# A change to a kernel

A Trainium2 kernel in raw Bass. Each change is traced through the code before it is run; then its result is given, and at the end why.

## The inputs

From the reference program:

~~~python
kernel_name = 'mk_conv_seq_d2_conv_nchw512_d00502'
_drawn_inputs = setup_inputs
def setup_inputs(seed: int = 0):
    np.random.seed(seed)
    _w = jnp.asarray
    def _rec_inputs():
        import jax
        import jax.numpy as jnp
        _gk = jax.random.key(seed)
        x = -9.26e-05 + 0.9999 * jax.random.normal(jax.random.fold_in(_gk, 1), (8, 512, 96, 96), jnp.float32)
        return x
    x = _rec_inputs()
    def _L0_conv_setup():
        import jax, jax.numpy as jnp
        import numpy as np
        N, C, H, W = (8, 512, 96, 96)
        CQK = C // 8
        NEG = -1e+30
        key = jax.random.key(seed)
        ks = jax.random.split(key, 8)
        s = 0.02
        return {'x': jax.random.normal(ks[0], (N, C, H, W), dtype=jnp.float32), 'wq': jax.random.normal(ks[1], (CQK, C), dtype=jnp.float32) * s, 'bq': jax.random.normal(ks[2], (CQK,), dtype=jnp.float32) * s, 'wk': jax.random.normal(ks[3], (CQK, C), dtype=jnp.float32) * s, 'bk': jax.random.normal(ks[4], (CQK,), dtype=jnp.float32) * s, 'wv': jax.random.normal(ks[5], (C, C), dtype=jnp.float32) * s, 'bv': jax.random.normal(ks[6], (C,), dtype=jnp.float32) * s, 'gamma': jnp.float32(0.5)}
    _L0_conv_all = _L0_conv_setup()
    _L0_conv_in = {k: v for k, v in _L0_conv_all.items() if k in ('wq', 'bq', 'wk', 'bk', 'wv', 'bv', 'gamma', )}
    del _L0_conv_all
    def _L1_conv_setup():
        import jax, jax.numpy as jnp
        import numpy as np
        import jax.scipy.linalg as jsl
        EPS = 0.001
        GROUP_SIZE = 16
        key = jax.random.key(seed)
        x = jax.random.normal(key, (32, 512, 56, 56), dtype=jnp.float32)
        return {'x': x}
    _L1_conv_all = _L1_conv_setup()
    _L1_conv_in = {k: v for k, v in _L1_conv_all.items() if k in ()}
    del _L1_conv_all
    return {
        "x": x,
        "L0_conv_wq": _L0_conv_in["wq"],
        "L0_conv_bq": _L0_conv_in["bq"],
        "L0_conv_wk": _L0_conv_in["wk"],
        "L0_conv_bk": _L0_conv_in["bk"],
        "L0_conv_wv": _L0_conv_in["wv"],
        "L0_conv_bv": _L0_conv_in["bv"],
        "L0_conv_gamma": _L0_conv_in["gamma"],
    }
def setup_inputs(seed=0):
    import zlib
    import numpy as np
    out = dict(_drawn_inputs(seed))
    spreads = {}
    factors = {'L0_conv_bq': 8.0, 'L0_conv_bk': 8.0, 'L0_conv_bv': 8.0}
    for name, (base, spread) in spreads.items():
        noise = np.random.default_rng([zlib.crc32(name.encode()), seed]).standard_normal(out[name].shape)
        drawn = base * np.exp(spread * noise) if base else spread * noise
        out[name] = jnp.asarray(drawn.astype(out[name].dtype))
    for name, factor in factors.items():
        out[name] = (out[name] * factor).astype(out[name].dtype)
    return out
~~~

## The kernel

This version passes the check below. Parts that the changes do not touch are left out, as marked.

~~~python
from contextlib import ExitStack
import numpy as np
import concourse.bass as bass
from concourse import mybir
def criss_cross_whitening_kernel(nc, x, wq_t, bq, wk_t, bk, wv_t, bv, gamma, out):
    F32 = mybir.dt.float32
    F16 = mybir.dt.float16
    F32R = mybir.dt.float32r
    ALU = mybir.AluOpType
    ACT = mybir.ActivationFunctionType
    AX = mybir.AxisListType
    N, C, H, W = x.shape
    P = 128
    HW = H * W
    D = wq_t.shape[1]
    KC = C // P
    TP = 256
    NT = HW // TP
    SUB = TP // P
    TQ = 384
    NQ = HW // TQ
    QS = 6
    R = 8
    NG = H // R
    LS = 128
    RT = 4
    NTR = 2 * H // RT
    TB = 512
    NB = HW // TB
    SB = TB // P
    GS, EPS = 16, 0.001
    GROUPS = C // GS
    BPC = P // GS
    GC = 2 * P + 2
    HALF_TOP = 2.0 ** 15
    ATT_UP = 2.0 ** 14
    QP = 6
    PX = HW // QP
    assert NG % QP == 0 and NG // 4 == 3 and NG % 6 == 0 and NQ % QS == 0 and NB % 3 == 0 and NG % 3 == 0
    assert H == W and NT % 6 == 0 and NB % 2 == 0 and NG % 4 == 0 and H % R == 0 and KC % 2 == 0
    PAIR_A = NT
    PAIR_USES = PAIR_A + KC * 2 * NG
    PAIR_READY = KC * 2 * NG
    LINES = 2 * NG
    BANK_G = NTR
    BANK_USES = BANK_G + KC * NB
    UNITS = SUB * NT
    E_FIRST = 2
    C_SPLIT = E_FIRST + QP - 2
    C_FIRST = C_SPLIT + QP
    S_TILE = C_FIRST + QP + 2
    F_TILE = S_TILE + 2
    T_FIRST = F_TILE + 1
    TPT = 4
    X_AHEAD = 2
    R_LOAD = S_TILE
    R_BIAS = R_LOAD + 3
    Y_PIECE = 3 * TB
    YP = HW // Y_PIECE
    TURN_AT, GRAM_AT = 1, 4
    VS = 6
    RES = {cc * 2 * NG + 3 * p + TURN_AT + 3 + VS: (cc + 1, p) for cc in range(1, KC - 1) for p in range(YP)}
    assert GRAM_AT + NB <= 2 * NG and 2 * NG % VS == 0
    assert T_FIRST + NTR // TPT == NT - 1 and NTR % TPT == 0 and R_BIAS + 2 * YP < NT and NG // QP == SUB
    BIASED = KC * YP
    def first_group(t):
        if E_FIRST <= t < E_FIRST + QP:
            return (t - E_FIRST) * 2
        if C_FIRST <= t < C_FIRST + QP:
            return NG + (t - C_FIRST) * 2
        return None
    SMALL = 6
    CHAIN0 = 5
    BOUNDS = 14
    x_px = x.rearrange("n (k p) h w -> n p k (h w)", p=P)
    out_px = out.rearrange("n (k p) h w -> n k p (h w)", p=P)
    v_dram = nc.dram_tensor("v_dram", [N, KC, HW, 2, P], F16)
    y_dram = nc.dram_tensor("y_dram", [N, KC, P, HW], F32)
    v_rows = v_dram[:, :, :, :, :].rearrange("n k (y x) h c -> n k x y (h c)", x=W)
    v_cols = v_dram[:, :, :, :, :].rearrange("n k (y x) h c -> n k y x (h c)", x=W)
    v_tile = v_dram[:, :, :, :, :].rearrange("n k (q s) h c -> n q k (s h c)", s=SUB)
    gram_dram = nc.dram_tensor("gram_dram", [C, GC], F32)
    wmat_dram = nc.dram_tensor("wmat_dram", [GROUPS, GS, GS], F32)
    wbias_dram = nc.dram_tensor("wbias_dram", [GROUPS, GS], F32)
    ctx = ExitStack()
    with ctx:
        def sb(name, shape):
            return ctx.enter_context(nc.sbuf_tensor(name, shape, F32))
        def sem(name):
            return ctx.enter_context(nc.semaphore(name))
# ... lines 91 to 93 left out
        wv_hi = ctx.enter_context(nc.sbuf_tensor("wv_hi", [P, KC, C], F32R))
        wv_lo = ctx.enter_context(nc.sbuf_tensor("wv_lo", [P, KC, C], F32R))
        xt = sb("xt", [P, 2, KC, TP])
        xs = ctx.enter_context(nc.sbuf_tensor("xs", [P, 2, 2, KC, P], F32R))
        vbuf = ctx.enter_context(nc.sbuf_tensor("vbuf", [P, 2 * R * 2 * P], F16))
        ytr = ctx.enter_context(nc.sbuf_tensor("ytr", [P, 2, SB, GC], F16))
        pbuf = sb("pbuf", [P, 2 * RT * H])
        pstage = pbuf[0:H, :].rearrange("p (v r i) -> p v r i", v=2, r=RT)
        ytr_slots = [ytr[:, 0, :, :], ytr[:, 1, :, :],
                     pbuf[:, :].bitcast(F16)[:, 0:SB * GC].rearrange("p (s c) -> p s c", s=SB)]
# ... lines 104 to 114 left out
        vin = [place[:, u, :].rearrange("p (r c) -> p r c", r=R) for place in (xt_halves, xs_halves, vbuf_halves) for u in range(2)]
# ... lines 116 to 126 left out
        def row_piece(part, i):
            return part[:, i * PX:(i + 1) * PX]
        def col_piece(part, i):
            return part[:, i * R * H:(i + 1) * R * H].rearrange("p (l j) -> p l j", j=H)
        def qk_line(part, l):
            return part[0:D, l * H:(l + 1) * H]
        att_lines = att[0:H, :, :].rearrange("p o (l i) -> p (o l) i", i=H)
        att_parts = att[0:H, :, :].bitcast(F16).rearrange("p o (l h i) -> p (o l) h i", h=2, i=H)
        att4 = att[0:H, :, :].rearrange("p o (l i) -> p o l i", i=H)
        acc4 = qk[:, :, :].rearrange("p u (y x) -> p u y x", x=W)
# ... lines 137 to 142 left out
        v_up, v_down, y_up, y_down, y_down2, x_top, v_top, y_top, x_col = (cst[:, i:i + 1] for i in range(12, 21))
        qk_up, e_down, qk_top = (cst[:, i:i + 1] for i in range(21, 24))
        wqk_norm, bqk_sum = cst[:, 24:25], cst[:, 25:26]
        pair = ctx.enter_context(nc.psum_tensor("pair", [P, 2, 2, 512], F32))
        bank = ctx.enter_context(nc.psum_tensor("bank", [P, 2, 512], F32))
        misc = ctx.enter_context(nc.psum_tensor("misc", [P, 2, 512], F32))
        gram_ps, stat_ps = misc[:, 0, :], misc[:, 1, :]
        def as_lines(two_banks):
            return two_banks.rearrange("p b (r i) -> p (b r) i", i=LS)[:, :, 0:H]
        agg_lines = [as_lines(pair[:, v, :, :]) for v in range(2)]
        e_lines = [as_lines(bank[:, :, :]), as_lines(misc[:, :, :])]
        turn_ps = [bank[:, 0, :], bank[:, 1, :], stat_ps[:, :]]
        consts_loaded = sem("consts_loaded")
        consts_made = sem("consts_made")
        weights_scaled = sem("weights_scaled")
# ... lines 158 to 164 left out
        pair_ready = sem("pair_ready")
        pair_free = sem("pair_free")
# ... lines 167 to 175 left out
        bank_free = sem("bank_free")
# ... lines 177 to 183 left out
        biased = sem("biased")
        v_stored = [sem(f"v_stored{u}") for u in range(2)]
        v_loaded = [sem(f"v_loaded{u}") for u in range(VS)]
        group_max = sem("group_max")
        exp_done = sem("exp_done")
        masked = sem("masked")
        sums_done = sem("sums_done")
# ... lines 191 to 212 left out
        FT = 2304
        FN = HW // FT
        FB = 384
        HFB = FT // FB // 2
        TPN = KC * FN
        FS = 4
        KEPT = 2 * FN
        TILES = N * KC * FN
# ... lines 221 to 241 left out
        def place(i):
            if i < KEPT:
                return N - 1, KC - 2 + i // FN, i % FN
            return (i - KEPT) // TPN, (i - KEPT) % TPN // FN, i % FN
        block = ctx.enter_context(nc.Block())
        @block.sync
        def _(sp):
# ... lines 249 to 256 left out
            for n in range(0, N):
                def load_x(t):
                    sp.dma_start(xt[:, t % 2, :, :], x_px[n, :, :, t * TP:(t + 1) * TP]).then_inc(x_loaded[t % 2], 16)
                for u in range(QS):
                    sp.wait_ge(pair_free, n * PAIR_USES + 2)
                    sp.dma_start(xq[:, u, :, :], x_px[n, :, :, u * TQ:(u + 1) * TQ]).then_inc(xq_loaded[u], 16)
                for a, b in ((1, 2), (2, NQ // QS)):
# ... lines 264 to 268 left out
                    if a == 1:
                        for t in range(X_AHEAD):
                            load_x(t)
                def load_residual(cc, p):
                    if cc < 2:
                        sp.wait_ge(lines_ready, n * LINES + LINES)
                    else:
                        sp.wait_ge(bank_ready, n * BANK_USES + (BANK_G + (cc - 2) * NB + p * 3 + 5))
                        sp.wait_ge(y_stored[cc % 2][p], n * (KC // 2 * 16) + 32)
                    sp.dma_start(qk[:, cc % 2, p * Y_PIECE:(p + 1) * Y_PIECE],
                                 x_px[n, :, cc, p * Y_PIECE:(p + 1) * Y_PIECE]).then_inc(acc_loaded[cc % 2][p], 16)
                for t in range(X_AHEAD, NT):
                    sp.wait_ge(xs_lo, n * UNITS + (t - 1) * SUB)
                    load_x(t)
                    if 0 <= t - R_LOAD < 2 * YP:
                        load_residual(*divmod(t - R_LOAD, YP))
                def load_v(a):
                    cc, g = divmod(a, 2 * NG)
                    if a >= VS:
                        sp.wait_ge(pair_ready, n * PAIR_READY + (a - VS + 1))
                    elif a == 2:
                        sp.wait_ge(unit_read, n * UNITS + (UNITS + 4))
                    elif a == 4:
                        for u in range(2):
                            sp.wait_ge(v_stored[u], n * (8 * NT) + (8 * NT + 16))
                    lines = (v_rows, v_cols)[g // NG][n, cc, :, g % NG * R:(g % NG + 1) * R, :]
                    sp.dma_start(vin[a % VS][0:H, :, :], lines).then_inc(v_loaded[a % VS], 16)
                sp.wait_ge(xs_lo, n * UNITS + UNITS)
                for u in range(2):
                    sp.wait_ge(v_stored[u], n * (8 * NT) + (160 + 16))
                for a in range(KC * 2 * NG):
                    load_v(a)
                    if a in RES:
                        load_residual(*RES[a])
            def load_y(n, cc, f):
                sp.dma_start(fy[:, f, :], y_dram[n, cc, :, f * FT:(f + 1) * FT]).then_inc(fy_loaded[f], 16)
            sp.wait_ge(pair_free, N * PAIR_USES + 2)
            for u in range(2):
                for p in range(YP):
# ... lines 308 to 342 left out
        def _(pool):
            pool.memset(ident[:, :], 1.0).then_inc(consts_made, 1)
            pool.memset(gram_sb[:, :, :], 0.0).then_inc(consts_made, 1)
            pool.memset(ones_sq, 1.0).then_inc(consts_made, 1)
            pool.memset(ones_row[:, :], 1.0).then_inc(consts_made, 1)
            pool.memset(off_diag[:, :], 1.0).then_inc(consts_made, 1)
            pool.wait_ge(consts_made, 5)
            pool.affine_select(out=ident[:, :], in_=ident[:, :], compare_op=ALU.is_equal, fill=0.0, base=0,
                               pattern=[[-1, P]], channel_multiplier=1).then_inc(consts_made, 1)
            pool.affine_select(out=off_diag[:, :], in_=off_diag[:, :], compare_op=ALU.not_equal, fill=0.0, base=0,
                               pattern=[[-1, H]], channel_multiplier=1).then_inc(consts_made, 1)
            pool.wait_ge(consts_made, 7)
            for n in range(0, N):
                def low_part(t, q):
                    pool.wait_ge(xs_hi, n * UNITS + t * SUB + (q + 1))
                    pool.tensor_tensor(xs[:, q, 1, :, :], xt[:, t % 2, :, q::SUB], xs[:, q, 0, :, :].bitcast(F32),
                                       ALU.subtract).then_inc(xs_lo, 1)
                def mask(g):
                    pool.wait_ge(exp_done, n * LINES + (NG + g + 1))
                    cols = att4[:, 1, g * R:(g + 1) * R, :]
                    pool.tensor_tensor(cols, cols, off_diag[:, :].unsqueeze(1).broadcast_to([H, R, H]), ALU.mult).then_inc(masked, 1)
                def stage(i):
                    if i < 2:
                        pool.wait_ge(factors, n * 2 + 2)
                    else:
                        pool.wait_ge(bank_ready, n * BANK_USES + (i - 1 + 2))
                    l = i * RT
                    pool.tensor_tensor(pstage[:, i % 2, :, :], att_lines[:, l:l + RT, :],
                                       factor[:, l:l + RT].unsqueeze(2).broadcast_to([H, RT, H]),
                                       ALU.mult).then_inc(staged, 1)
                for q in range(SUB):
                    low_part(0, q)
                for t in range(NT):
                    e, late = first_group(t), first_group(t - 1)
                    i = (t - T_FIRST) * TPT
                    if late is not None and late >= NG:
                        mask(late + 1 - NG)
                    if t + 1 < NT:
                        low_part(t + 1, 0)
                    for v in (2, 3):
                        if 0 <= i and i + v < NTR:
                            stage(i + v)
                    if e is not None and e >= NG:
                        mask(e - NG)
                    if t + 1 < NT:
                        low_part(t + 1, 1)
                    if t == F_TILE:
                        stage(0)
                        stage(1)
                    for v in (4, 5):
                        if 0 <= i and i + v < NTR:
                            stage(i + v)
        @block.scalar
        def _(act):
# ... lines 397 to 409 left out
            for n in range(0, N):
                def high_part(t, q):
                    act.wait_ge(x_loaded[t % 2], n * (NT * 8) + (t // 2 + 1) * 16)
                    act.wait_ge(unit_read, n * UNITS + t * SUB + (q + 3))
                    nc.scalar.copy(xs[:, q, 0, :, :], xt[:, t % 2, :, q::SUB]).then_inc(xs_hi, 1)
                def values_high(t):
                    u = t % 2
                    act.wait_ge(unit_read, n * UNITS + t * SUB + (SUB + 4))
                    act.wait_ge(v_stored[u], n * (8 * NT) + t // 2 * 16 + 16)
                    nc.scalar.activation(vout[:, u, :, :, 0, :].rearrange("p k s c -> p s k c"),
                                         pair[:, u, :, :].rearrange("p s (k c) -> p s k c", c=P),
                                         ACT.Identity, scale=v_up).then_inc(v_high, 1)
                def store_v(t):
                    act.wait_ge(pair_free, n * PAIR_USES + (t + 3))
                    act.dma_start(v_tile[n, t * P:(t + 1) * P, :, :],
                                  vout[:, t % 2, :, :, :, :].rearrange("p k s h c -> p k (s h c)")).then_inc(v_stored[t % 2], 16)
                def exponentials(e):
                    act.wait_ge(line_free, n * LINES + (e + 3))
                    flat = att[0:H, :, :].rearrange("p o i -> p (o i)")[:, e * R * H:(e + 1) * R * H]
                    nc.scalar.activation(flat, flat, ACT.Exp, scale=e_down[0:H, :]).then_inc(exp_done, 1)
                def turned_high(i):
                    act.wait_ge(bank_ready, n * BANK_USES + (i + 3))
                    nc.scalar.activation(att_parts[:, i * RT:(i + 1) * RT, 0, :],
                                         bank[0:H, i % 2, 0:RT * H].rearrange("p (r i) -> p r i", i=H),
                                         ACT.Copy, scale=ATT_UP).then_inc(bank_high, 1)
                def add_bias(cc, p):
                    act.wait_ge(acc_loaded[cc % 2][p], n * (KC // 2 * 16) + (cc // 2 * 16 + 16))
                    piece = qk[:, cc % 2, p * Y_PIECE:(p + 1) * Y_PIECE]
                    nc.scalar.activation(piece, piece, ACT.Identity, bias=out_bias[:, cc:cc + 1]).then_inc(biased, 1)
# ... lines 439 to 448 left out
                def qk_part(i):
                    nc.scalar.activation(row_piece(qk_hi, i), row_piece(qk_raw, i), ACT.Identity, scale=qk_up).then_inc(qk_high, 1)
                def qk_col_part(g):
                    act.wait_ge(lines_ready, n * LINES + (g + 1))
                    nc.scalar.activation(col_piece(qk_hi, g), raw_cols[:, g * R:(g + 1) * R, :],
                                         ACT.Identity, scale=qk_up).then_inc(qk_high, 1)
                def move(i, part, moved):
                    act.dma_start(moved[0:D, i * PX:(i + 1) * PX], part[D:2 * D, i * PX:(i + 1) * PX]).then_inc(keys_moved[i], 16)
                def move_high(i, o=0):
                    act.wait_ge(qk_high, n * (QP + NG) + (QP + 2 * i + 2 if o else i + 1))
                    move(i, qk_hi, k_hi)
                def move_low(i, o=0):
                    act.wait_ge(qk_low, n * (QP + NG) + (QP + 2 * i + 2 if o else i + 1))
                    move(i, qk_lo, k_lo)
# ... lines 463 to 525 left out
                for cc in range(KC):
                    cu = cc % 2
                    for p in range(YP):
                        if p == 0:
                            act.wait_ge(pair_free, n * PAIR_USES + (PAIR_A + 2 + (cc + 1) * 2 * NG))
                        act.dma_start(y_dram[n, cc, :, p * Y_PIECE:(p + 1) * Y_PIECE],
                                      qk[:, cu, p * Y_PIECE:(p + 1) * Y_PIECE]).then_inc(y_stored[cu][p], 16)
                        for u in range(3):
                            act.wait_ge(bank_ready, n * BANK_USES + (BANK_G + cc * NB + p * 3 + u + 3))
                            act.wait_ge(ytr_free[u], n * (KC * NB // 3) + (cc * NB // 3 + p + 1))
                            nc.scalar.activation(ytr_slots[u][:, :, 0:P], turn_ps[u].rearrange("p (s c) -> p s c", c=P),
                                                 ACT.Copy, scale=y_up).then_inc(bank_high, 1)
# ... lines 538 to 551 left out
            def finish_act(before, u, i, n, cc, f):
                act.wait_ge(out_stored[u], before * (16 // FS) + (i // FS + 1) * 16)
                for b in range(HFB):
                    act.wait_ge(fin_ready[0], before * HFB + (i * HFB + b + 1))
                    nc.scalar.activation(fo[:, u, 2 * b * FB:(2 * b + 1) * FB], bank[:, (i * HFB + b) % 2, 0:FB],
                                         ACT.Identity, bias=wbias[:, cc:cc + 1]).then_inc(fin_free[0], 1)
                for e in range(2):
                    act.wait_ge(fin_free[e], before * HFB + ((i + 1) * HFB + 2))
                act.dma_start(out_px[n, cc, :, f * FT:(f + 1) * FT], fo[:, u, :]).then_inc(out_stored[u], 16)
# ... lines 561 to 568 left out
        def _(dve):
            nc.vector.sem_inc(pair_free, 2)
            nc.vector.sem_inc(line_free, 2)
            nc.vector.sem_inc(bank_free, 2)
            nc.vector.sem_inc(gram_added, 1)
            nc.vector.sem_inc(fin_free[1], 2)
            steps = [0]
            def link(ins):
                steps[0] += 1
                ins.then_inc(chain, 1)
                dve.wait_ge(chain, steps[0])
# ... lines 580 to 592 left out
            for n in range(0, N):
                def values_low(t):
                    u = t % 2
                    dve.wait_ge(v_high, n * NT + t + 1)
                    for q in range(SUB):
                        last = nc.vector.scalar_tensor_tensor(
                            vout[:, u, :, q, 1, :], pair[:, u, q, :].rearrange("p (k c) -> p k c", c=P), v_up,
                            vout[:, u, :, q, 0, :], ALU.mult, ALU.subtract)
                    last.then_inc(pair_free, 1)
                def line_max(e):
                    o, g = divmod(e, NG)
                    mx = max_r if o == 0 else max_c
                    dve.wait_ge(lines_ready, n * LINES + (e + 1))
                    nc.vector.tensor_reduce(mx[:, g * R:(g + 1) * R], e_lines[e % 2][0:H], AX.X, ALU.max).then_inc(group_max, 1)
                def line_minus(e):
                    o, g = divmod(e, NG)
                    mx = max_r if o == 0 else max_c
                    dve.wait_ge(group_max, n * LINES + (e + 1))
                    nc.vector.tensor_tensor(att4[:, o, g * R:(g + 1) * R, :], e_lines[e % 2][0:H],
                                            mx[:, g * R:(g + 1) * R].unsqueeze(2).broadcast_to([H, R, H]),
                                            ALU.subtract).then_inc(line_free, 1)
                def line_sum(e):
                    o, g = divmod(e, NG)
                    if o == 0:
                        dve.wait_ge(exp_done, n * LINES + (e + 1))
                    else:
                        dve.wait_ge(masked, n * NG + (g + 1))
                    nc.vector.tensor_reduce((sum_r, sum_c)[o][:, g * R:(g + 1) * R], att4[:, o, g * R:(g + 1) * R, :],
                                            AX.X, ALU.add).then_inc(sums_done, 1)
                def qk_rest(i):
                    dve.wait_ge(qk_high, n * (QP + NG) + (i + 1))
                    nc.vector.scalar_tensor_tensor(row_piece(qk_lo, i), row_piece(qk_raw, i), qk_up,
                                                   row_piece(qk_hi, i), ALU.mult, ALU.subtract).then_inc(qk_low, 1)
                def qk_col_rest(g):
                    dve.wait_ge(qk_high, n * (QP + NG) + (QP + g + 1))
                    nc.vector.scalar_tensor_tensor(col_piece(qk_lo, g), raw_cols[:, g * R:(g + 1) * R, :], qk_up,
                                                   col_piece(qk_hi, g), ALU.mult, ALU.subtract).then_inc(qk_low, 1)
                def turned_low(i):
                    dve.wait_ge(bank_high, n * BANK_USES + (i + 1))
                    nc.vector.scalar_tensor_tensor(
                        att_parts[:, i * RT:(i + 1) * RT, 1, :], bank[0:H, i % 2, 0:RT * H].rearrange("p (r i) -> p r i", i=H), ATT_UP,
                        att_parts[:, i * RT:(i + 1) * RT, 0, :], ALU.mult, ALU.subtract).then_inc(bank_free, 1)
                def small(k, ins, base):
                    ins.then_inc(chain, 1)
                    dve.wait_ge(chain, n * (SMALL + BOUNDS) + (CHAIN0 + base + k))
# ... lines 638 to 642 left out
                dve.wait_ge(x_seen, n * NQ + NQ)
                nc.vector.tensor_reduce(x_col, xmax[:, :], AX.X, ALU.max).then_inc(bound_m, 1)
                dve.wait_ge(bound_t, n * 2 + 1)
                nc.vector.tensor_reduce(x_top[0:1, :], stat_ps[0:1, 0:P], AX.X, ALU.max).then_inc(bound_m, 1)
                dve.wait_ge(bound_t, n * 2 + 2)
                small(1, nc.vector.tensor_copy(x_top, stat_ps[:, P:P + 1]), 0)
# ... lines 649 to 669 left out
                for t in range(E_FIRST, NT):
# ... lines 671 to 701 left out
                    if t == F_TILE:
                        dve.wait_ge(stat_t, n * 2 + 2)
                        nc.vector.tensor_copy(fac_c, fac_ps).then_inc(factors, 1)
                    for v in (-2, -1, 0, 1):
                        if 0 <= i + v < NTR:
                            turned_low(i + v)
                values_low(NT - 1)
                nc.vector.memset(ytr_slots[2][:, :, 2 * P:GC], 1.0)
                def accumulate(cc, a):
                    cu = cc % 2
                    o, g = divmod(a, NG)
                    if o == 0:
                        dve.wait_ge(biased, n * BIASED + (cc * YP + g * YP // NG + 1))
                    elif g == 0:
                        dve.wait_ge(pair_free, n * PAIR_USES + (PAIR_A + 2 + (2 * cc + 1) * NG))
                    dve.wait_ge(pair_ready, n * PAIR_READY + (cc * 2 * NG + a + 1))
                    l = g * R
                    dst = acc4[:, cu, l:l + R, :] if o == 0 else acc4[:, cu, :, l:l + R]
                    part = agg_lines[a % 2] if o == 0 else agg_lines[a % 2].rearrange("p r y -> p y r")
                    nc.vector.scalar_tensor_tensor(dst, part, v_down, dst, ALU.mult, ALU.add).then_inc(pair_free, 1)
                def y_low(cc, b):
                    dve.wait_ge(bank_high, n * BANK_USES + (BANK_G + cc * NB + b + 1))
                    nc.vector.scalar_tensor_tensor(ytr_slots[b % 3][:, :, P:2 * P], turn_ps[b % 3].rearrange("p (s c) -> p s c", c=P),
                                                   y_up, ytr_slots[b % 3][:, :, 0:P], ALU.mult, ALU.subtract).then_inc(bank_free, 1)
                def gram_add(cc):
                    dve.wait_ge(ytr_free[2], n * (KC * NB // 3) + ((cc + 1) * NB // 3 + 1))
                    nc.vector.scalar_tensor_tensor(gram_sb[:, cc, 2 * P:GC], gram_ps[:, 2 * P:GC], y_down,
                                                   gram_sb[:, cc, 2 * P:GC], ALU.mult, ALU.add)
                    nc.vector.scalar_tensor_tensor(gram_sb[:, cc, 0:2 * P], gram_ps[:, 0:2 * P], y_down2,
                                                   gram_sb[:, cc, 0:2 * P], ALU.mult, ALU.add).then_inc(gram_added, 1)
                for a in range(2 * NG):
                    accumulate(0, a)
                for cc in range(1, KC):
                    for a in range(2 * NG):
                        accumulate(cc, a)
                        b = a - (TURN_AT + 1)
                        if 0 <= b < NB:
                            y_low(cc - 1, b)
                    gram_add(cc - 1)
                for b in range(NB):
                    y_low(KC - 1, b)
                gram_add(KC - 1)
            steps[0] = CHAIN0 + N * (SMALL + BOUNDS)
            INV = 1.0 / (N * HW)
# ... lines 746 to 777 left out
            def finish_dve(before, u, i, cc):
                dve.wait_ge(out_stored[u], before * (16 // FS) + (i // FS + 1) * 16)
                for b in range(HFB):
                    dve.wait_ge(fin_ready[1], before * HFB + (i * HFB + b + 1))
                    nc.vector.tensor_scalar(fo[:, u, (2 * b + 1) * FB:(2 * b + 2) * FB], pair[:, (i * HFB + b) % 2, 0, 0:FB],
                                            wbias[:, cc:cc + 1], None, ALU.add).then_inc(fin_free[1], 1)
# ... lines 784 to 791 left out
        def _(pe):
# ... lines 793 to 806 left out
            for n in range(0, N):
                def project_v(t, q):
                    if q == 0:
                        pe.wait_ge(pair_free, n * PAIR_USES + (t + 1))
                    pe.wait_ge(xs_lo, n * UNITS + t * SUB + (q + 1))
                    terms = [(xs[:, q, a, k, :], w[:, k, :]) for k in range(KC)
                             for a, w in ((1, wv_hi), (0, wv_lo), (0, wv_hi))]
                    for i, (lhs, rhs) in enumerate(terms):
                        last = nc.tensor.matmul(pair[:, t % 2, q, :], lhs, rhs, start=i == 0, stop=i == len(terms) - 1)
                    last.then_inc(unit_read, 1)
# ... lines 817 to 830 left out
                def turn_attention(i):
                    pe.wait_ge(staged, n * NTR + (i + 1))
                    pe.wait_ge(bank_free, n * BANK_USES + (i + 1))
                    for r in range(RT):
                        last = nc.tensor.transpose(bank[0:H, i % 2, r * H:(r + 1) * H], pstage[:, i % 2, r, :], ident[0:H, 0:H])
                    last.then_inc(bank_ready, 1)
                def project_qk(t, u, load):
                    pe.wait_ge(xq_loaded[u], n * (NQ // QS * 16) + load * 16)
                    pe.wait_ge(bank_free, n * BANK_USES + 2)
                    pe.wait_ge(qk_free, n * NQ + t + 1)
                    for k in range(KC):
                        last = nc.tensor.matmul(bank[:, u % 2, 0:TQ], wqk[:, k, :], xq[:, u, k, :], start=k == 0, stop=k == KC - 1)
                    last.then_inc(qk_ready, 1)
                for j in range(0, NQ // QS - 1):
                    for u in range(QS):
                        project_qk(j * QS + u, u, j + 1)
                for t in range(NQ - QS, NQ):
                    if t == NQ - 2:
                        pe.wait_ge(bound_m, n * 2 + 1)
                        nc.tensor.transpose(stat_ps[0:1, 0:P], x_col, ident[:, :]).then_inc(bound_t, 1)
                    if t == NQ - 1:
                        pe.wait_ge(bound_m, n * 2 + 2)
                        nc.tensor.matmul(stat_ps[:, P:P + 1], ones_row[:, :], x_top[0:1, :], start=True, stop=True).then_inc(bound_t, 1)
                    project_qk(t, t % QS, NQ // QS)
                pe.wait_ge(qk_free, n * NQ + (NQ + 2))
                for t in range(NT):
                    e = first_group(t)
                    i = (t - T_FIRST) * TPT
                    for q in range(SUB):
# ... lines 860 to 862 left out
                        if 0 <= i < NTR:
                            turn_attention(i + 2 * q)
                            turn_attention(i + 2 * q + 1)
                    if t == S_TILE - 1:
                        pe.wait_ge(sums_done, n * LINES + LINES)
                        nc.tensor.transpose(stat_ps[0:H, 0:H], max_c, ident[0:H, 0:H])
                        nc.tensor.transpose(stat_ps[0:H, H:2 * H], sum_c, ident[0:H, 0:H]).then_inc(stat_t, 1)
                    if t == F_TILE - 1:
                        pe.wait_ge(chain, n * (SMALL + BOUNDS) + (CHAIN0 + BOUNDS + 6))
                        nc.tensor.transpose(stat_ps[0:H, 2 * H:3 * H], fac_ct, ident[0:H, 0:H]).then_inc(stat_t, 1)
                def aggregate(cc, a):
                    v = a % VS
                    if cc == 0 and a == 0:
                        pe.wait_ge(bank_free, n * BANK_USES + (BANK_G + 2))
                    pe.wait_ge(v_loaded[v], n * (KC * 2 * NG // VS * 16) + (cc * (2 * NG // VS) + a // VS + 1) * 16)
                    pe.wait_ge(pair_free, n * PAIR_USES + (PAIR_A + cc * 2 * NG + a + 1))
                    for r in range(R):
                        for i, (vh, ah) in enumerate(((1, 0), (0, 1), (0, 0))):
                            last = nc.tensor.matmul(agg_lines[a % 2][:, r, :],
                                                    vin[v][0:H, r, vh * P:(vh + 1) * P],
                                                    att_parts[:, a * R + r, ah, :], start=i == 0, stop=i == 2)
                    last.then_inc(pair_ready, 1)
                def turn(cc, b):
                    if b == 0:
                        pe.wait_ge(pair_free, n * PAIR_USES + (PAIR_A + 2 + (cc + 1) * 2 * NG))
                    pe.wait_ge(bank_free, n * BANK_USES + (BANK_G + cc * NB + max(b, 2)))
                    for s in range(SB):
                        last = nc.tensor.transpose(turn_ps[b % 3][:, s * P:(s + 1) * P],
                                                   qk[:, cc % 2, (b * SB + s) * P:(b * SB + s + 1) * P], ident[:, :])
                    last.then_inc(bank_ready, 1)
                def products(cc, b):
                    if b == 0:
                        pe.wait_ge(gram_added, n * KC + (cc + 1))
                    pe.wait_ge(bank_free, n * BANK_USES + (BANK_G + cc * NB + b + 3))
                    for s in range(SB):
                        nc.tensor.matmul(gram_ps[:, 0:GC], ytr_slots[b % 3][:, s, 0:P], ytr_slots[b % 3][:, s, :],
                                         start=b == 0 and s == 0, stop=False, skip_group_check=True)
                        last = nc.tensor.matmul(gram_ps[:, 2 * P:GC], ytr_slots[b % 3][:, s, P:2 * P], ytr_slots[b % 3][:, s, 2 * P:GC],
                                                start=False, stop=b == NB - 1 and s == SB - 1, skip_group_check=True)
                    last.then_inc(ytr_free[b % 3], 1)
                for a in range(2 * NG):
                    aggregate(0, a)
                for cc in range(1, KC):
                    for a in range(2 * NG):
                        aggregate(cc, a)
                        if 0 <= a - TURN_AT < NB:
                            turn(cc - 1, a - TURN_AT)
                        if 0 <= a - GRAM_AT < NB:
                            products(cc - 1, a - GRAM_AT)
                turn(KC - 1, 0)
                turn(KC - 1, 1)
                for b in range(NB):
# ... lines 915 to 918 left out
            def finish(before, i, cc, src):
                for b in range(HFB):
                    for e, dst in enumerate((bank[:, (i * HFB + b) % 2, 0:FB], pair[:, (i * HFB + b) % 2, 0, 0:FB])):
                        pe.wait_ge(fin_free[e], before * HFB + (i * HFB + b + 1))
                        nc.tensor.matmul(dst, wmat[:, cc, :], src[:, (2 * b + e) * FB:(2 * b + e + 1) * FB],
                                         start=True, stop=True).then_inc(fin_ready[e], 1)
            def finish_loaded(before, i, cc, f):
                pe.wait_ge(fy_loaded[f], before * (16 // FS) + ((i - KEPT) // FS + 1) * 16)
                finish(before, i, cc, fy[:, f, :])
# ... lines 928 to 936 left out
def kernel(**inputs):
# ... lines 938 to 950 left out
    args = [nc.dram_tensor(name, a.shape, mybir.dt.from_np(a.dtype), kind="ExternalInput").ap()
            for name, a in arrays.items()]
    out = nc.dram_tensor("out", arrays["x"].shape, mybir.dt.float32, kind="ExternalOutput")
# ... lines 954 to 957 left out
~~~

## The check

Each version is built for the chip and then run in the instruction-level simulator with its race detector on. The run must end, and the outputs must be finite and agree with the reference within bounds. A version can fail by a data race, a semaphore race, a deadlock, NaN or inf, wrong values, a read of memory that it has not written, or a refusal by the build. The simulator fills memory that was never written with NaN and refuses most reads of bytes that still belong to an earlier tile.

## Change 1, to the kernel above

~~~diff
--- before.py
+++ after.py
@@ -39,8 +39,18 @@
     assert NG % QP == 0 and NG // 4 == 3 and NG % 6 == 0 and NQ % QS == 0 and NB % 3 == 0 and NG % 3 == 0
     assert H == W and NT % 6 == 0 and NB % 2 == 0 and NG % 4 == 0 and H % R == 0 and KC % 2 == 0
     PAIR_A = NT
-    PAIR_USES = PAIR_A + KC * 2 * NG
-    PAIR_READY = KC * 2 * NG
+    EARLY = {25: ((0, 0), (0, 1)), 26: ((0, 2), (0, 3)), 27: ((0, 4), (0, 5)), 28: ((0, 6), (0, 7)), 29: ((0, 8),),
+             30: ((1, 0), (1, 1)), 31: ((1, 2), (1, 3)), 32: ((1, 4), (1, 5)), 33: ((0, 9), (1, 6)), 34: ((1, 7),)}
+    EARLY_GROUPS = [group for t in sorted(EARLY) for group in EARLY[t]]
+    NE = len(EARLY_GROUPS)
+    GROUPS_LEFT = [(1, 8), (1, 9), (0, 10), (1, 10), (0, 11), (1, 11)]
+    GROUPS_LEFT += [(cc, a) for cc in range(2) for a in range(NG, 2 * NG)]
+    GROUPS_LEFT += [(cc, a) for cc in range(2, KC) for a in range(2 * NG)]
+    NA = len(GROUPS_LEFT)
+    DONE = [max(k for k, (c, a) in enumerate(GROUPS_LEFT) if c == cc) + 1 for cc in range(KC)]
+    assert sorted(EARLY_GROUPS + GROUPS_LEFT) == [(cc, a) for cc in range(KC) for a in range(2 * NG)]
+    PAIR_USES = PAIR_A + NA
+    PAIR_READY = NA
     LINES = 2 * NG
     BANK_G = NTR
     BANK_USES = BANK_G + KC * NB
@@ -57,10 +67,15 @@
     R_BIAS = R_LOAD + 3
     Y_PIECE = 3 * TB
     YP = HW // Y_PIECE
-    TURN_AT, GRAM_AT = 1, 4
     VS = 6
-    RES = {cc * 2 * NG + 3 * p + TURN_AT + 3 + VS: (cc + 1, p) for cc in range(1, KC - 1) for p in range(YP)}
-    assert GRAM_AT + NB <= 2 * NG and 2 * NG % VS == 0
+    TURNS = {DONE[0] + 1 + b // 2: ((0, b - b % 2), (0, b - b % 2 + 1)) for b in range(NB)}
+    PRODUCTS = {k + 2: blocks for k, blocks in TURNS.items()}
+    for cc in range(1, KC - 1):
+        TURNS.update({DONE[cc] + 1 + b: ((cc, b),) for b in range(NB)})
+        PRODUCTS.update({DONE[cc] + 4 + b: ((cc, b),) for b in range(NB)})
+    RES = {k + 1 + VS: (blocks[0][0] + 2, p) for p in range(YP) for k, blocks in TURNS.items()
+           if blocks[0][0] < KC - 2 and any(b == 3 * p + 2 for _, b in blocks)}
+    assert max(PRODUCTS) < NA and max(RES) < NA and NA % VS == 0 and max(EARLY) < NT
     assert T_FIRST + NTR // TPT == NT - 1 and NTR % TPT == 0 and R_BIAS + 2 * YP < NT and NG // QP == SUB
     BIASED = KC * YP
     def first_group(t):
@@ -97,6 +112,8 @@
         xs = ctx.enter_context(nc.sbuf_tensor("xs", [P, 2, 2, KC, P], F32R))
         vbuf = ctx.enter_context(nc.sbuf_tensor("vbuf", [P, 2 * R * 2 * P], F16))
         ytr = ctx.enter_context(nc.sbuf_tensor("ytr", [P, 2, SB, GC], F16))
+        vearly = ctx.enter_context(nc.sbuf_tensor("vearly", [P, R * 2 * P], F16))
+        vin_early = [ytr[:, :, :, 0:2 * P].rearrange("p u s c -> p (u s) c"), vearly[:, :].rearrange("p (r c) -> p r c", r=R)]
         pbuf = sb("pbuf", [P, 2 * RT * H])
         pstage = pbuf[0:H, :].rearrange("p (v r i) -> p v r i", v=2, r=RT)
         ytr_slots = [ytr[:, 0, :, :], ytr[:, 1, :, :],
@@ -151,6 +168,7 @@
             return two_banks.rearrange("p b (r i) -> p (b r) i", i=LS)[:, :, 0:H]
         agg_lines = [as_lines(pair[:, v, :, :]) for v in range(2)]
         e_lines = [as_lines(bank[:, :, :]), as_lines(misc[:, :, :])]
+        early_lines = as_lines(misc[:, :, :])
         turn_ps = [bank[:, 0, :], bank[:, 1, :], stat_ps[:, :]]
         consts_loaded = sem("consts_loaded")
         consts_made = sem("consts_made")
@@ -184,6 +202,9 @@
         biased = sem("biased")
         v_stored = [sem(f"v_stored{u}") for u in range(2)]
         v_loaded = [sem(f"v_loaded{u}") for u in range(VS)]
+        early_loaded = [sem(f"early_loaded{u}") for u in range(2)]
+        early_ready = sem("early_ready")
+        early_free = sem("early_free")
         group_max = sem("group_max")
         exp_done = sem("exp_done")
         masked = sem("masked")
@@ -277,29 +298,43 @@
                         sp.wait_ge(y_stored[cc % 2][p], n * (KC // 2 * 16) + 32)
                     sp.dma_start(qk[:, cc % 2, p * Y_PIECE:(p + 1) * Y_PIECE],
                                  x_px[n, :, cc, p * Y_PIECE:(p + 1) * Y_PIECE]).then_inc(acc_loaded[cc % 2][p], 16)
+                def wait_rows_stored(g):
+                    for u in range(2):
+                        last = (3 * g + 2 - u) // 2
+                        sp.wait_ge(v_stored[u], n * (8 * NT) + (last * 16 + 32))
+                def load_early(j):
+                    cc, g = EARLY_GROUPS[j]
+                    if j >= 2:
+                        sp.wait_ge(early_ready, n * NE + (j - 1))
+                    wait_rows_stored(g)
+                    sp.dma_start(vin_early[j % 2][0:H, :, :], v_rows[n, cc, :, g * R:(g + 1) * R, :]).then_inc(early_loaded[j % 2], 16)
                 for t in range(X_AHEAD, NT):
                     sp.wait_ge(xs_lo, n * UNITS + (t - 1) * SUB)
                     load_x(t)
                     if 0 <= t - R_LOAD < 2 * YP:
                         load_residual(*divmod(t - R_LOAD, YP))
-                def load_v(a):
-                    cc, g = divmod(a, 2 * NG)
-                    if a >= VS:
-                        sp.wait_ge(pair_ready, n * PAIR_READY + (a - VS + 1))
-                    elif a == 2:
+                    for group in EARLY.get(t - 1, ()):
+                        load_early(EARLY_GROUPS.index(group))
+                def load_v(k):
+                    cc, a = GROUPS_LEFT[k]
+                    o, g = divmod(a, NG)
+                    if k >= VS:
+                        sp.wait_ge(pair_ready, n * PAIR_READY + (k - VS + 1))
+                    elif k == 2:
                         sp.wait_ge(unit_read, n * UNITS + (UNITS + 4))
-                    elif a == 4:
+                        wait_rows_stored(g)
+                    elif k == 4:
                         for u in range(2):
                             sp.wait_ge(v_stored[u], n * (8 * NT) + (8 * NT + 16))
-                    lines = (v_rows, v_cols)[g // NG][n, cc, :, g % NG * R:(g % NG + 1) * R, :]
-                    sp.dma_start(vin[a % VS][0:H, :, :], lines).then_inc(v_loaded[a % VS], 16)
+                    lines = (v_rows, v_cols)[o][n, cc, :, g * R:(g + 1) * R, :]
+                    sp.dma_start(vin[k % VS][0:H, :, :], lines).then_inc(v_loaded[k % VS], 16)
                 sp.wait_ge(xs_lo, n * UNITS + UNITS)
                 for u in range(2):
-                    sp.wait_ge(v_stored[u], n * (8 * NT) + (160 + 16))
-                for a in range(KC * 2 * NG):
-                    load_v(a)
-                    if a in RES:
-                        load_residual(*RES[a])
+                    sp.wait_ge(v_stored[u], n * (8 * NT) + (15 * 16 + 16))
+                for k in range(NA):
+                    load_v(k)
+                    if k in RES:
+                        load_residual(*RES[k])
             def load_y(n, cc, f):
                 sp.dma_start(fy[:, f, :], y_dram[n, cc, :, f * FT:(f + 1) * FT]).then_inc(fy_loaded[f], 16)
             sp.wait_ge(pair_free, N * PAIR_USES + 2)
@@ -527,7 +562,7 @@
                     cu = cc % 2
                     for p in range(YP):
                         if p == 0:
-                            act.wait_ge(pair_free, n * PAIR_USES + (PAIR_A + 2 + (cc + 1) * 2 * NG))
+                            act.wait_ge(pair_free, n * PAIR_USES + (PAIR_A + 2 + DONE[cc]))
                         act.dma_start(y_dram[n, cc, :, p * Y_PIECE:(p + 1) * Y_PIECE],
                                       qk[:, cu, p * Y_PIECE:(p + 1) * Y_PIECE]).then_inc(y_stored[cu][p], 16)
                         for u in range(3):
@@ -569,6 +604,7 @@
         def _(dve):
             nc.vector.sem_inc(pair_free, 2)
             nc.vector.sem_inc(line_free, 2)
+            nc.vector.sem_inc(early_free, 1)
             nc.vector.sem_inc(bank_free, 2)
             nc.vector.sem_inc(gram_added, 1)
             nc.vector.sem_inc(fin_free[1], 2)
@@ -627,6 +663,25 @@
                     dve.wait_ge(qk_high, n * (QP + NG) + (QP + g + 1))
                     nc.vector.scalar_tensor_tensor(col_piece(qk_lo, g), raw_cols[:, g * R:(g + 1) * R, :], qk_up,
                                                    col_piece(qk_hi, g), ALU.mult, ALU.subtract).then_inc(qk_low, 1)
+                def accumulate_early(j):
+                    cc, g = EARLY_GROUPS[j]
+                    dve.wait_ge(biased, n * BIASED + (cc * YP + g * YP // NG + 1))
+                    dve.wait_ge(early_ready, n * NE + (j + 1))
+                    dst = acc4[:, cc, g * R:(g + 1) * R, :]
+                    nc.vector.scalar_tensor_tensor(dst, early_lines, v_down, dst, ALU.mult, ALU.add).then_inc(early_free, 1)
+                def accumulate(k):
+                    cc, a = GROUPS_LEFT[k]
+                    cu = cc % 2
+                    o, g = divmod(a, NG)
+                    if o == 0:
+                        dve.wait_ge(biased, n * BIASED + (cc * YP + g * YP // NG + 1))
+                    elif g == 0:
+                        dve.wait_ge(pair_free, n * PAIR_USES + (PAIR_A + 2 + k))
+                    dve.wait_ge(pair_ready, n * PAIR_READY + (k + 1))
+                    l = g * R
+                    dst = acc4[:, cu, l:l + R, :] if o == 0 else acc4[:, cu, :, l:l + R]
+                    part = agg_lines[k % 2] if o == 0 else agg_lines[k % 2].rearrange("p r y -> p y r")
+                    nc.vector.scalar_tensor_tensor(dst, part, v_down, dst, ALU.mult, ALU.add).then_inc(pair_free, 1)
                 def turned_low(i):
                     dve.wait_ge(bank_high, n * BANK_USES + (i + 1))
                     nc.vector.scalar_tensor_tensor(
@@ -702,23 +757,18 @@
                     if t == F_TILE:
                         dve.wait_ge(stat_t, n * 2 + 2)
                         nc.vector.tensor_copy(fac_c, fac_ps).then_inc(factors, 1)
-                    for v in (-2, -1, 0, 1):
+                    for v in (-2, -1):
                         if 0 <= i + v < NTR:
                             turned_low(i + v)
+                    for group in EARLY.get(t - 1, ())[1:]:
+                        accumulate_early(EARLY_GROUPS.index(group))
+                    for v in (0, 1):
+                        if 0 <= i + v < NTR:
+                            turned_low(i + v)
+                    for group in EARLY.get(t, ())[:1]:
+                        accumulate_early(EARLY_GROUPS.index(group))
                 values_low(NT - 1)
                 nc.vector.memset(ytr_slots[2][:, :, 2 * P:GC], 1.0)
-                def accumulate(cc, a):
-                    cu = cc % 2
-                    o, g = divmod(a, NG)
-                    if o == 0:
-                        dve.wait_ge(biased, n * BIASED + (cc * YP + g * YP // NG + 1))
-                    elif g == 0:
-                        dve.wait_ge(pair_free, n * PAIR_USES + (PAIR_A + 2 + (2 * cc + 1) * NG))
-                    dve.wait_ge(pair_ready, n * PAIR_READY + (cc * 2 * NG + a + 1))
-                    l = g * R
-                    dst = acc4[:, cu, l:l + R, :] if o == 0 else acc4[:, cu, :, l:l + R]
-                    part = agg_lines[a % 2] if o == 0 else agg_lines[a % 2].rearrange("p r y -> p y r")
-                    nc.vector.scalar_tensor_tensor(dst, part, v_down, dst, ALU.mult, ALU.add).then_inc(pair_free, 1)
                 def y_low(cc, b):
                     dve.wait_ge(bank_high, n * BANK_USES + (BANK_G + cc * NB + b + 1))
                     nc.vector.scalar_tensor_tensor(ytr_slots[b % 3][:, :, P:2 * P], turn_ps[b % 3].rearrange("p (s c) -> p s c", c=P),
@@ -729,15 +779,12 @@
                                                    gram_sb[:, cc, 2 * P:GC], ALU.mult, ALU.add)
                     nc.vector.scalar_tensor_tensor(gram_sb[:, cc, 0:2 * P], gram_ps[:, 0:2 * P], y_down2,
                                                    gram_sb[:, cc, 0:2 * P], ALU.mult, ALU.add).then_inc(gram_added, 1)
-                for a in range(2 * NG):
-                    accumulate(0, a)
-                for cc in range(1, KC):
-                    for a in range(2 * NG):
-                        accumulate(cc, a)
-                        b = a - (TURN_AT + 1)
-                        if 0 <= b < NB:
-                            y_low(cc - 1, b)
-                    gram_add(cc - 1)
+                for k in range(NA):
+                    accumulate(k)
+                    for block_done in TURNS.get(k - 1, ()):
+                        y_low(*block_done)
+                    if k + 1 in DONE[1:]:
+                        gram_add(DONE.index(k + 1) - 1)
                 for b in range(NB):
                     y_low(KC - 1, b)
                 gram_add(KC - 1)
@@ -853,6 +900,16 @@
                         nc.tensor.matmul(stat_ps[:, P:P + 1], ones_row[:, :], x_top[0:1, :], start=True, stop=True).then_inc(bound_t, 1)
                     project_qk(t, t % QS, NQ // QS)
                 pe.wait_ge(qk_free, n * NQ + (NQ + 2))
+                def aggregate_early(j):
+                    cc, g = EARLY_GROUPS[j]
+                    pe.wait_ge(bank_free, n * BANK_USES + (g * R // RT + R // RT + 2))
+                    pe.wait_ge(early_loaded[j % 2], n * (NE // 2 * 16) + (j // 2 + 1) * 16)
+                    pe.wait_ge(early_free, n * NE + (j + 1))
+                    for r in range(R):
+                        for i, (vh, ah) in enumerate(((1, 0), (0, 1), (0, 0))):
+                            last = nc.tensor.matmul(early_lines[:, r, :], vin_early[j % 2][0:H, r, vh * P:(vh + 1) * P],
+                                                    att_parts[:, g * R + r, ah, :], start=i == 0, stop=i == 2)
+                    last.then_inc(early_ready, 1)
                 for t in range(NT):
                     e = first_group(t)
                     i = (t - T_FIRST) * TPT
@@ -863,6 +920,8 @@
                         if 0 <= i < NTR:
                             turn_attention(i + 2 * q)
                             turn_attention(i + 2 * q + 1)
+                        for group in EARLY.get(t, ())[q:q + 1]:
+                            aggregate_early(EARLY_GROUPS.index(group))
                     if t == S_TILE - 1:
                         pe.wait_ge(sums_done, n * LINES + LINES)
                         nc.tensor.transpose(stat_ps[0:H, 0:H], max_c, ident[0:H, 0:H])
@@ -870,21 +929,22 @@
                     if t == F_TILE - 1:
                         pe.wait_ge(chain, n * (SMALL + BOUNDS) + (CHAIN0 + BOUNDS + 6))
                         nc.tensor.transpose(stat_ps[0:H, 2 * H:3 * H], fac_ct, ident[0:H, 0:H]).then_inc(stat_t, 1)
-                def aggregate(cc, a):
-                    v = a % VS
-                    if cc == 0 and a == 0:
+                def aggregate(k):
+                    cc, a = GROUPS_LEFT[k]
+                    v = k % VS
+                    if k == 0:
                         pe.wait_ge(bank_free, n * BANK_USES + (BANK_G + 2))
-                    pe.wait_ge(v_loaded[v], n * (KC * 2 * NG // VS * 16) + (cc * (2 * NG // VS) + a // VS + 1) * 16)
-                    pe.wait_ge(pair_free, n * PAIR_USES + (PAIR_A + cc * 2 * NG + a + 1))
+                    pe.wait_ge(v_loaded[v], n * (NA // VS * 16) + (k // VS + 1) * 16)
+                    pe.wait_ge(pair_free, n * PAIR_USES + (PAIR_A + k + 1))
                     for r in range(R):
                         for i, (vh, ah) in enumerate(((1, 0), (0, 1), (0, 0))):
-                            last = nc.tensor.matmul(agg_lines[a % 2][:, r, :],
+                            last = nc.tensor.matmul(agg_lines[k % 2][:, r, :],
                                                     vin[v][0:H, r, vh * P:(vh + 1) * P],
                                                     att_parts[:, a * R + r, ah, :], start=i == 0, stop=i == 2)
                     last.then_inc(pair_ready, 1)
                 def turn(cc, b):
                     if b == 0:
-                        pe.wait_ge(pair_free, n * PAIR_USES + (PAIR_A + 2 + (cc + 1) * 2 * NG))
+                        pe.wait_ge(pair_free, n * PAIR_USES + (PAIR_A + 2 + DONE[cc]))
                     pe.wait_ge(bank_free, n * BANK_USES + (BANK_G + cc * NB + max(b, 2)))
                     for s in range(SB):
                         last = nc.tensor.transpose(turn_ps[b % 3][:, s * P:(s + 1) * P],
@@ -900,15 +960,16 @@
                         last = nc.tensor.matmul(gram_ps[:, 2 * P:GC], ytr_slots[b % 3][:, s, P:2 * P], ytr_slots[b % 3][:, s, 2 * P:GC],
                                                 start=False, stop=b == NB - 1 and s == SB - 1, skip_group_check=True)
                     last.then_inc(ytr_free[b % 3], 1)
-                for a in range(2 * NG):
-                    aggregate(0, a)
-                for cc in range(1, KC):
-                    for a in range(2 * NG):
-                        aggregate(cc, a)
-                        if 0 <= a - TURN_AT < NB:
-                            turn(cc - 1, a - TURN_AT)
-                        if 0 <= a - GRAM_AT < NB:
-                            products(cc - 1, a - GRAM_AT)
+                for k in range(NA):
+                    aggregate(k)
+                    if k < DONE[1]:
+                        for cc, b in PRODUCTS.get(k, ()):
+                            products(cc, b)
+                    for cc, b in TURNS.get(k, ()):
+                        turn(cc, b)
+                    if k >= DONE[1]:
+                        for cc, b in PRODUCTS.get(k, ()):
+                            products(cc, b)
                 turn(KC - 1, 0)
                 turn(KC - 1, 1)
                 for b in range(NB):
~~~

### Trace

1. Hunks in order.
 - Constants: `EARLY`, `EARLY_GROUPS`, `GROUPS_LEFT`, `NA`, `DONE`; `PAIR_USES`, `PAIR_READY`; `TURNS`, `PRODUCTS`, `RES` rebuilt.
 - SBUF: new `vearly`; `vin_early[0]` is a view of `ytr`.
 - PSUM: `early_lines` covers both `misc` banks. Semaphores: `early_loaded[2]`, `early_ready`, `early_free`.
 - SP: `wait_rows_stored`, `load_early`, `load_v(k)`. ACT: one wait uses `DONE[cc]`.
 - DVE: `early_free` seeded with 1; `accumulate_early`; `accumulate(k)`; a new loop for y_low and gram_add.
 - PE: `aggregate_early`; `aggregate(k)`; `turn` wait; a new loop order.

2. Constants. KC=4, NG=12, NT=36, NTR=48, NB=18, YP=6, T_FIRST=23. `EARLY` holds 8+1+6+2+1 = 18 groups, so NE=18. `GROUPS_LEFT` has 6+24+48 = 78, so NA=78 and 78 % 6 = 0. Together they are all 96 pairs once each. DONE = [18, 30, 54, 78]. `TURNS`: cc 0 at k=19..27, cc 1 at 31..48, cc 2 at 55..72, no key shared. `PRODUCTS`: 21..29, 34..51, 58..75. `RES`: cc 2 at 27,28,30,31,33,34 and cc 3 at 40..55 step 3. Every assert holds.

3. Space and shapes. `vearly` adds 4096 bytes a partition; the total cannot be formed from the printed lines. `vin_early[0]` merges u (stride 4·258) with s (stride 258), a uniform stride, giving [P, 8, 256] f16. It leaves columns 256 and 257 alone, so the ones column survives. The matmul operands are fp16 SBUF into fp32 PSUM; each output is 96 columns at a 128 stride, within a bank. `accumulate_early` has one PSUM input.

4. Are the v rows in DRAM before an early load? Group g covers pixels 768g..768g+767, tiles 3g..3g+2. `last = (3 * g + 2 - u) // 2` is the last store index of parity u. With the base of 16 implied by `values_high`, the value `last * 16 + 32` means that store has landed. For g=9: 256 on both. One store per parity is in flight, since `values_high` waits for the previous one; so partial counts cannot satisfy the wait. The remaining loads: k=0,1 (g 8, 9) wait `15 * 16 + 16` = 256, right for tile 29; k=2 waits for group 10, which k=3 shares; k=4 waits for everything.

5. Slot reuse in `vin_early`. Load j waits `early_ready` ≥ j-1, so aggregate j-2 is complete. `early_loaded` counts 9·16 per image per slot, as the PE formula has it. Loads 0 and 1 of a new image have no wait on `ytr_free`. Is `ytr` still read by the previous image's products? SP waits `xs_lo` and `v_stored` of this image, which follow `unit_read`, incremented by PE after those products; the Trainium skill (PE page) says matmuls complete in program order. The other direction: ACT writes `ytr` only after `bank_ready` for turn(0,0), which follows all early aggregates on PE. Closed.

6. `misc` banks. The last earlier tenant is `fac_ps`, read by DVE at t=22. `aggregate_early(0)` waits `bank_free` ≥ 4, turned_low(1), which DVE runs after that copy; the Trainium skill says the VectorE queue is strict FIFO. Each later early aggregate waits `early_free` ≥ j+1, the read of j-1. Next tenant: turn(0,2) writes `stat_ps`, after turn(0,0)'s wait for `PAIR_A + 2 + DONE[0]`, which DVE reaches past every early accumulate. products(0,0) writes `gram_ps` later still. No overlap.

7. Attention readiness. Group g uses lines 8g..8g+7, turns 2g and 2g+1; `g * R // RT + R // RT + 2` = 2g+4 is turned_low(2g+1) done with base 2. At t=25, q=0, g=0 needs turned_low(1), two tiles old. At t=33, g=9 needs turned_low(19) while turn 40 runs.

8. Accumulator readiness. `biased` ≥ cc·6+g//2+1 matches 16-row pieces. The residual loads are at SP t=20..31; the add_bias calls are in omitted lines, with R_BIAS=23 suggesting one per tile from there: (1,0) at t=30 needs the seventh, t=29. Early groups appear in that order. Columns for cc=0 at k=6 wait `PAIR_A + 2 + k`, a DVE increment after all early ones, so row writes have landed. Likewise cc=1 at k=18.

9. Can the early path deadlock? SP at t does load_x(t), then loads EARLY[t-1]. At t=27 it loads j=2,3 and waits `early_ready` ≥ 2: aggregate 1, PE t=25 q=1. That needs load 1 (SP t=26, needing only `xs_lo` ≥ 50, tile 24) and accumulate 0 (DVE end of t=25, after turned_low 8, 9, from turns at q=0). load_x(28) waits behind this, but is needed by ACT only for tile 28. At DVE t=26: turned_low 10, 11, accumulate 1, turned_low 12, 13, accumulate 2. PE t=26: turn 12 needs turned_low(10), turn 13 needs (11), aggregate 2 needs accumulate 1: all precede. The single at 29 shifts j parity, yet SP t=31 waits for j=7, 8, PE t=28, 29. Last: j=17 loads at SP t=35, after `xs_lo` ≥ 68, tile 33, ready before PE t=34 finishes. No cycle in the printed lines.

10. Does the doubled turn rate deadlock? PE k=19: turns 0,1. k=20: turn 3 needs y_low(0), which DVE does after accumulate(20); aggregate(20) was issued first. k=21: products 0,1 come before turns 4,5; turn 5 needs y_low(2) at DVE k=21. ACT block 3 needs product 0, already passed. k=22: turn 7 needs y_low(4), ACT block 4 needs product 1 at k=21. k=27: turn 17 needs y_low(14), DVE k=27. Products 16, 17 at k=29 need y_low at DVE k=28. gram_add(0) at DVE k=29 waits product 17, issued after aggregate(29). For cc ≥ 1 the offsets equal the old ones: turn at +1, products at +4 after the turn, y_low at +2; gram_add at k=53 and 77.

11. Residuals for cc=2. Key 27 for p=0 follows aggregate(21), after turn 2 at k=20; key 34 for p=5 needs turn 17 (k=27), and its load_v waits aggregate(28). The accumulate that uses p=5 is k=40. For p=2: key 30 waits aggregate(24), past turn 9, which needs y_low(6), an ACT block of the same p. So even an add_bias placed right after its piece does not close a loop; its exact place is omitted. cc=3: key 55, needed at k=64.

12. Main-loop counts. load_v(k) waits `pair_ready` ≥ k-5, aggregate k-6, the slot's last reader. `v_loaded` uses 13·16 per image. `pair_free` ≥ 36+k+1 is accumulate(k-2) on that pair half. The ACT store and the PE turn both wait for DONE[cc]. Each agrees.

13. Weighing. No fault was met. The riskiest access is the early matmul into `misc`, shared with factors, turns and the Gram sum; `pe.wait_ge(early_free, n * NE + (j + 1))` together with the `bank_free` wait closes it, and turn(0,0)'s `DONE[0]` wait closes its end. Residual doubt is SBUF space and the omitted ACT order. A pass is forecast.

Verdict before the run: it passes the check (chance of passing: 88 in 100).

### Result

The version passed the check. It also gave the right result on a Trainium2 chip.

## Why change 1 passed

A near version failed with a data race:

~~~text
RaceCondition: Single-core race (core 0)
READ(v_dram) without proper synchronization with prior op WRITE(v_dram) that updates v_stored0 to 288, but this READ only waited on v_stored0 >= 272. Both are SDMA packets (numbered per (queue, engine) ring, over the whole run, in the order their producers registered them): prior is packets on HWDGE queue of Activation (qActDynamicHW) engines 0,1,2,3,4,5,6,7,8,9,10,11,12,13,14,15 (#56 on engine 0); current is packets on HWDGE queue of SP (qSPDynamicHW) engines 0,1,2,3,4,5,6,7,8,9,10,11,12,13,14,15 (#100 on engine 0): different DMA queues, and nothing but a waited semaphore orders packets acros [cut]
[cut]
~~~

From that version to this one:

~~~diff
--- before.py
+++ after.py
@@ -299,11 +299,13 @@
                     sp.dma_start(qk[:, cc % 2, p * Y_PIECE:(p + 1) * Y_PIECE],
                                  x_px[n, :, cc, p * Y_PIECE:(p + 1) * Y_PIECE]).then_inc(acc_loaded[cc % 2][p], 16)
+                def wait_rows_stored(g):
+                    for u in range(2):
+                        last = (3 * g + 2 - u) // 2
+                        sp.wait_ge(v_stored[u], n * (8 * NT) + (last * 16 + 32))
                 def load_early(j):
                     cc, g = EARLY_GROUPS[j]
                     if j >= 2:
                         sp.wait_ge(early_ready, n * NE + (j - 1))
-                    for u in range(2):
-                        last = (3 * g + 2 - u) // 2
-                        sp.wait_ge(v_stored[u], n * (8 * NT) + (last * 16 + 32))
+                    wait_rows_stored(g)
                     sp.dma_start(vin_early[j % 2][0:H, :, :], v_rows[n, cc, :, g * R:(g + 1) * R, :]).then_inc(early_loaded[j % 2], 16)
                 for t in range(X_AHEAD, NT):
@@ -321,6 +323,5 @@
                     elif k == 2:
                         sp.wait_ge(unit_read, n * UNITS + (UNITS + 4))
-                        for u in range(2):
-                            sp.wait_ge(v_stored[u], n * (8 * NT) + (8 * NT - 16))
+                        wait_rows_stored(g)
                     elif k == 4:
                         for u in range(2):
~~~

The easiest place to break is the first loads of `GROUPS_LEFT`, issued while the last `v_dram` stores are still landing. At `k == 2` the group is (0, 10), so `load_v` reads rows of tiles 30 to 32. Tile 32 is stored by Activation as the seventeenth even-parity store, which takes `v_stored[0]` from 272 to 288 for n = 0, counting the base of 16 that `values_high` implies.

The near version waited `8 * NT - 16` = 272 on both parities. That suffices for parity 1, whose last tile 31 gives 272, but is one store short for parity 0. Its message has these numbers: a write that updates `v_stored0` to 288 and an SP read that waited for 272. The pair is the tile 32 store and a load of group 10, at `k == 2` or at k = 3 behind it: in the printed code no other load of `v_dram` rests on a wait of 272 for parity 0.

`wait_rows_stored(g)` computes (30 + 2 - 0) // 2 = 16, hence 16·16 + 32 = 288, and for u = 1 gives 272. The load at k = 3 is also group 10 and follows on SP. Groups 8 and 9 are covered by 256 on both, and `k == 4` waits for 304, all stores.

The deciding rule, that only a waited semaphore orders packets of different DMA queues, is in the message and in the Trainium skill on DMA. The near version on a chip: not run.

The trace in hindsight. The forecast was right. Step 4 decided it: it derived the store counts per group, 256 for group 9, and noted that k = 2 waits for group 10 and k = 3 shares it. It did not work out the 288, and step 13 ranked `misc` as riskier.

Step 9 is false where load 1 is said to need "only `xs_lo` ≥ 50": `load_early` also calls `wait_rows_stored(1)`, 64 on both parities, for tiles 3 to 5. The finding stands. Step 8 is false where it says that the early groups appear in the order of `biased`: `EARLY` takes (0, 9), which needs the fifth piece, after (1, 5), which needs the ninth. That is harmless, since the earlier piece is already biased.

Step 4's base of 16 was inferred from `values_high`. Step 8's add_bias timing and part of step 11 rested on left-out lines. The result settles that the space in step 3 suffices and that the omitted order does not deadlock.

To carry over. When a change reorders loads of a DRAM buffer so that they overlap its stores, recompute for each load the highest store index per parity that its rows need, and compare that with each semaphore wait; one value for both parities can be a store short.
